# A change to a kernel

A Trainium2 kernel in raw Bass. Each change is traced through the code before it is run; then its result is given, and at the end why.

## The inputs

From the reference program:

~~~python
kernel_name = 'mk_decoder_preln_d1_seqx_r8_3b52e6'
~~~

The reference program's inputs, by name, type and shape:

~~~text
x: float32 [16, 64, 256]
ctx_512: float32 [16, 64, 64]
L0_attn_wq_codes: float32 [256, 2048]
L0_attn_wq_scales: float32 [8, 2048]
L0_attn_bq: float32 [2048]
L0_attn_wk_codes: float32 [256, 2048]
L0_attn_wk_scales: float32 [8, 2048]
L0_attn_bk: float32 [2048]
L0_attn_wv_codes: float32 [256, 2048]
L0_attn_wv_scales: float32 [8, 2048]
L0_attn_bv: float32 [2048]
L0_attn_wo_codes: float32 [2048, 256]
L0_attn_wo_scales: float32 [64, 256]
L0_attn_bo: float32 [256]
L0_xattn_Wq: float32 [2048, 256]
L0_xattn_w_kc_q: float32 [16, 128, 192]
L0_xattn_w_kc_kv: float32 [16, 128, 64]
L0_xattn_W_qr: float32 [16, 192, 64]
L0_xattn_W_kr: float32 [16, 64, 64]
L0_xattn_Wo: float32 [256, 2048]
L0_ffn_Wg: float32 [16, 256]
L0_ffn_W1: float32 [16, 176, 256]
L0_ffn_W3: float32 [16, 176, 256]
L0_ffn_W2: float32 [16, 256, 176]
L0_ffn_Ws1: float32 [352, 256]
L0_ffn_Ws3: float32 [352, 256]
L0_ffn_Ws2: float32 [256, 352]
~~~

## The kernel

This version passes the check below. Parts that the changes do not touch are left out, as marked.

~~~python
from contextlib import ExitStack
import concourse.bass as bass
from concourse import mybir
F = mybir.dt.float32
R = mybir.dt.float32r
ALU = mybir.AluOpType
ACT = mybir.ActivationFunctionType
AX = mybir.AxisListType.X
NT = 8
NH = 16
NU = 18
INV_SQRT_D = 128.0 ** -0.5
PLANS = (((0, 0, 0, 3, 0, 1, 1),) * 4, ((0, 0, 0, 5, 2, 1, 1),) * 4)
EARLY = "r", "ra", "r", "rb", "r", "", "rr", "", "c"
LATER = "rr", "", "r", "", "r", "", "rr"
WARM = 30, 30
class Lane:
    def __init__(self, eng, sem):
        self.eng, self.sem, self.n, self.seen = eng, sem, 0, {}
    def after(self, *events):
        for e in events:
            if e is None:
                continue
            who, sem, v = e
            if self.seen.get(who, 0) < v:
                self.eng.wait_ge(sem, v)
                self.seen[who] = v
        return self.eng
    def mark(self, ins):
        self.n += 1
        ins.then_inc(self.sem, 1)
        return (self.sem.name, self.sem, self.n)
class Bank:
    def __init__(self, ap):
        self.ap, self.read = ap, ()
class Ring:
    def __init__(self, items):
        self.items, self.i = items, 0
    def take(self):
        x = self.items[self.i % len(self.items)]
        self.i += 1
        return x
def program(nc, x, codes, scl, woc, wos, bq, bk, bv, bo, tabs, cks, tri, kvc, wqr, wkr, kckv, wot, wqx,
            kcq, wg, w13, w2, out):
    with ExitStack() as ctx:
        def sem(name):
            return ctx.enter_context(nc.semaphore(name))
        pe = Lane(nc.tensor, sem("s_pe"))
        ac = Lane(nc.scalar, sem("s_act"))
        dv = Lane(nc.vector, sem("s_dve"))
        po = Lane(nc.gpsimd, sem("s_pool"))
        sp = Lane(nc.sync, sem("s_sp"))
        def at(name, offset, shape, dt=F):
            return nc.alloc_sbuf_tensor_at(name, shape, dt, offset=offset)
        dma_sems = {}
        def load(lane, key, dst, src, *free):
            if key not in dma_sems:
                dma_sems[key] = [sem("d_" + key), 0]
            s = dma_sems[key]
            lane.after(*free)
            lane.eng.dma_start(dst, src).then_inc(s[0], 16)
            s[1] += 16
            return ("d_" + key, s[0], s[1])
        ofs = [(nc.sbuf_base + 31) // 32 * 32]
        def keep(name, shape, dt=F):
            n = 4
            for d in shape[1:]:
                n *= d
            n = (n + 31) // 32 * 32
            t = at(name, ofs[0], shape, dt)
            ofs[0] += n
            return t
        xs = keep("xs", [128, NT, 256])
        xTh = keep("xTh", [128, 2, 1024], R)
        xTl = keep("xTl", [128, 2, 1024], R)
# ... lines 76 to 87 left out
        bvl = keep("bvl", [128, NH], R)
        bst = keep("bst", [128, 4, 8])
        half = keep("half", [128, 1])
        rst = keep("rst", [128, 4])
        mx = keep("mx", [128, 16])
        sums = keep("sums", [128, 16])
        rs = keep("rs", [128, 16])
        xh = keep("xh", [128, 4, 256])
        MF = ofs[0]
        raw = [at(f"raw{i}", MF + 12288 * i, [128, 2, 3, 512]) for i in range(2)]
# ... lines 98 to 100 left out
        W = at("W", R1, [128, 2, 3, 2048], R)
# ... lines 102 to 110 left out
        GB = R1 + 30464
# ... lines 112 to 119 left out
        gr = at("gr", GB + 14400, [128, 16])
        g4 = at("g4", GB + 14464, [128, 4])
        gs = at("gs", GB + 14528, [128, 16])
        comb = at("comb", GB + 14592, [128, NT, 16])
        combh = at("combh", GB + 15104, [128, 4, 16])
        assert GB + 15104 + 256 <= R1 + 49152
        R2 = R1 + 49152
        wo = at("wo", R2, [128, NH, 256], R)
        S2 = R2 + 16384
        sclB = at("sclB", S2, [128, 2, 3, 512])
        wor = at("wor", S2 + 12288, [128, 4, 256])
        wob = at("wob", S2 + 16384, [128, 4, 256])
        Mq = at("Mq", S2, [128, 32, 128])
        Mk = at("Mk", S2 + 16384, [128, 8, 128])
        Fk = at("Fk", S2, [128, NH, 64])
        Fo = at("Fo", S2 + 4096, [128, NH, 256])
        Aq = [at(f"Aq{i}", S2 + 7168 * i, [128, 4, 256]) for i in range(2)]
        Akc = [at(f"Akc{i}", S2 + 7168 * i + 4096, [128, 4, 192]) for i in range(2)]
        wgr = at("wgr", R2 + 33280, [128, 2, 128])
        wgh = at("wgh", R2 + 34304, [128, 2, 128], R)
        wgl = at("wgl", R2 + 35328, [128, 2, 128], R)
        R3 = R2 + 36864
        W13 = (R2, R3 + 16384)
        w13r = [at(f"w13r{i}", W13[i], [128, 2, 704]) for i in range(2)]
        w13h = [at(f"w13h{i}", W13[i] + 5632, [128, 2, 704], R) for i in range(2)]
        w13l = [at(f"w13l{i}", W13[i] + 11264, [128, 2, 704], R) for i in range(2)]
        qT = at("qT", R3, [128, 4, 512])
        kT = at("kT", R3 + 8192, [128, 4, 512])
        V = at("V", R3 + 16384, [128, 4, 512])
        Pb = at("Pb", R3 + 24576, [128, 16, 128])
        PT = [at(f"PT{i}", R3 + 32768 + 2048 * i, [128, 512]) for i in range(2)]
        OTh = [at(f"OTh{i}", R3 + 36864 + 2048 * i, [128, 512], R) for i in range(2)]
        OTl = [at(f"OTl{i}", R3 + 40960 + 2048 * i, [128, 512], R) for i in range(2)]
        qP = [at("qP0", R3, [128, 8, 512]), at("qP1", R2 + 16896, [128, 8, 512])]
        tt = [at(f"tt{i}", R3 + 16384 + 2048 * i, [128, 512]) for i in range(4)]
        rp = [at(f"rp{i}", R3 + 24576 + 4096 * i, [128, 2, 512]) for i in range(3)]
        PX = at("PX", R3 + 36864, [128, 2, 8, 64])
        CT = at("CT", R3 + 40960, [128, 8, 128])
        kvr = at("kvr", R3 + 32768, [128, 16, 64])
        kvt = at("kvt", R3 + 36864, [128, 16, 64])
        kvu = sm[:, :].rearrange("p (b d) -> p b d", d=64)
        assert R3 + 45056 <= nc.sbuf_usable_end
        psum = nc.alloc_psum_tensor("psum", [128, 4096], F)
        banks = [Bank(psum[:, 512 * i:512 * i + 512]) for i in range(8)]
        ring = Ring([banks[i] for i in (0, 1, 4, 5)])
        SB = Bank(psum[:, 1024:2048])
        def b3(t2, c):
            return t2.rearrange("p (a c) -> p a c", c=c)
        def f32(ap):
            return ap.bitcast(F)
        e = po.mark(po.eng.memset(ident[:, :], 0.0))
        po.after(e)
        e_id = po.mark(po.eng.affine_select(out=ident[:, :], in_=ident[:, :], compare_op=ALU.not_equal, fill=1.0,
                                            base=0, pattern=[[-1, 128]], channel_multiplier=1))
        e_half = po.mark(po.eng.memset(half[:, :], -0.5))
        e_kvz = [po.mark(po.eng.memset(kv2[:, :, :], 0.0))]
        e_pbz = po.mark(po.eng.memset(Pb[:, :, :], 0.0))
        e_x = [load(sp, "x0", xs[:, 0:4, :], x[:, 0:4, :])]
        e_scl = [None] * 4
        e_wor = [None] * 4
        def load_w(hq, raw_free, scl_free, wo_free):
            e_scl[hq] = []
            for a, b in ((0, 2), (2, 3)):
                ev = load(sp, f"raw{hq % 2}_{a}", raw[hq % 2][:, :, a:b, :], codes[hq][:, :, a:b, :], raw_free)
                for k in range(4):
                    es = load(sp, f"scl_{a}", sclB[32 * k:32 * k + 32, :, a:b, :],
                              scl[hq, k][:, a:b, :].partition_broadcast(32), *(scl_free[a // 2] or ()))
                e_scl[hq].append((a, b, ev, es))
                if a == 0 and hq == 0:
                    e_x.append(load(sp, "x1", xs[:, 4:8, :], x[:, 4:8, :]))
            load(sp, "wor", wor[:, :, :], woc[hq], wo_free)
            for k in range(4):
                ev = load(sp, "wor", wob[32 * k:32 * k + 32, :, :], wos[hq, k].partition_broadcast(32), wo_free)
            e_wor[hq] = ev
        load_w(0, None, (None, None), None)
        load(ac, "cst", bqs[:, :], bq)
        load(ac, "cst", bks[:, :], bk)
        load(ac, "cst", bvs[:, :], bv)
        load(ac, "cst", rowb[:, :], bo.partition_broadcast(128))
        load(ac, "cst", cksb[:, :, :], cks)
        e_cst = load(ac, "cst", tab[:, :, :, :], tabs)
        e_kvr = load(ac, "kvr", kvr[:, :, :], kvc)
        e_w = [None] * 4
        e_wo = [None] * 4
        e_wqk = [None] * 4
        def weights_qk(hq):
            a, b, ev, es = e_scl[hq][0]
            dv.after(ev, es)
            n = 2 if hq == 0 else 1
            e_wqk[hq] = []
            for i in range(n):
                lo, hi = 512 // n * i, 512 // n * (i + 1)
                e_wqk[hq].append(dv.mark(dv.eng.tensor_tensor(
                    W[:, :, a:b, 512 * hq + lo:512 * hq + hi], raw[hq % 2][:, :, a:b, lo:hi],
                    sclB[:, :, a:b, lo:hi], ALU.mult)))
        def weights_vo(hq):
            a, b, ev, es = e_scl[hq][1]
            dv.after(ev, es)
            e_w[hq] = dv.mark(dv.eng.tensor_tensor(
                W[:, :, a:b, 512 * hq:512 * hq + 512], raw[hq % 2][:, :, a:b, :], sclB[:, :, a:b, :], ALU.mult))
            dv.after(e_wor[hq])
            e_wo[hq] = dv.mark(dv.eng.tensor_tensor(wo[:, 4 * hq:4 * hq + 4, :], wor[:, :, :], wob[:, :, :],
                                                    ALU.mult))
        xh_read = [None] * 4
        e_xT = [None] * NT
        e_xh = [None] * NT
        def norm(tiles, ready):
            ev = {}
            for t, r in zip(tiles, ready):
                dv.after(r)
                ev[t] = dv.mark(dv.eng.bn_stats(bst[:, t % 4, 0:6], xs[:, t, :]))
            for t in tiles:
                dv.after(ev[t])
                ev[t] = dv.mark(dv.eng.bn_aggr(bst[:, t % 4, 6:8], bst[:, t % 4, 0:6]))
            for t in tiles:
                dv.after(ev[t])
                ev[t] = dv.mark(dv.eng.tensor_scalar(bst[:, t % 4, 7:8], bst[:, t % 4, 7:8], 1e-5, None, ALU.add))
            for t in tiles:
                po.after(ev[t], e_half)
                ev[t] = po.mark(po.eng.tensor_tensor(rst[:, t % 4:t % 4 + 1], bst[:, t % 4, 7:8], half[:, :],
                                                     ALU.pow))
            for t in tiles:
                i = t % 4
                dv.after(ev[t], xh_read[i])
                e_xh[t] = dv.mark(dv.eng.tensor_scalar(xh[:, i, :], xs[:, t, :], bst[:, i, 6:7], rst[:, i:i + 1],
                                                       ALU.subtract, ALU.mult))
        def norm_turn(t, xT_free=None):
            i = t % 4
            b = ring.take()
            pe.after(e_xh[t], e_id, *b.read)
            pe.eng.transpose(b.ap[:, 0:128], xh[:, i, 0:128], ident[:, :])
            e = pe.mark(pe.eng.transpose(b.ap[:, 128:256], xh[:, i, 128:256], ident[:, :]))
            xh_read[i] = e
            src = b3(b.ap[:, 0:256], 128)
            hi = xTh[:, :, 128 * t:128 * t + 128]
            ac.after(e, xT_free)
            e_hi = ac.mark(ac.eng.activation(hi, src, ACT.Copy))
            dv.after(e_hi)
            e = dv.mark(dv.eng.tensor_tensor(xTl[:, :, 128 * t:128 * t + 128], src, f32(hi), ALU.subtract))
            b.read = (e,)
            e_xT[t] = e
        def norm_turns(tiles):
            for t in tiles:
                norm_turn(t)
            yield
        qk_read = [None]
        v_read = [None] * 4
        e_q = [None] * 4
        e_k = [None] * 4
        e_v = [None] * 4
        e_proj = [None] * 8
        def project_qk(c):
            g, hq = divmod(c, 4)
            pe.after(*[e_xT[4 * g + i] for i in range(4)])
            for h in range(4):
                pe.after(e_wqk[hq][0 if h < 2 else -1])
                for m in range(2):
                    b = ring.take()
                    pe.after(*b.read)
                    n = 0
                    for kt in range(2):
                        for xp in (xTh, xTl):
                            ins = pe.eng.matmul(b.ap, W[:, kt, m, 512 * hq + 128 * h:512 * hq + 128 * h + 128],
                                                xp[:, kt, 512 * g:512 * g + 512], start=(n == 0), stop=(n == 3))
                            n += 1
                    e = pe.mark(ins)
                    i = 4 * hq + h
                    if m == 0 or h < 3:
                        dst, bias, es = (qT, bqs, e_q) if m == 0 else (kT, bks, e_k)
                        ac.after(e, e_cst, qk_read[0])
                        es[h] = ac.mark(ac.eng.activation(dst[:, h, :], b.ap, ACT.Identity, bias=bias[:, i:i + 1]))
                        b.read = (es[h],)
                    else:
                        dv.after(e, e_cst, qk_read[0])
                        e_k[h] = dv.mark(dv.eng.tensor_scalar(kT[:, h, :], b.ap, bks[:, i:i + 1], None, ALU.add))
                        b.read = (e_k[h],)
                yield
        def project_v(c, tiles=range(4)):
            g, hq = divmod(c, 4)
            pe.after(e_w[hq])
            for i in tiles:
                t = 4 * g + i
                b = ring.take()
                pe.after(*b.read)
                n = 0
                for kt in range(2):
                    for xp in (xTh, xTl):
                        ins = pe.eng.matmul(b.ap, xp[:, kt, 128 * t:128 * t + 128],
                                            W[:, kt, 2, 512 * hq:512 * hq + 512], start=(n == 0), stop=(n == 3))
                        n += 1
                e = pe.mark(ins)
                e_proj[c] = e
                if i % 2 == 0:
                    ac.after(e, v_read[i])
                    e_v[i] = ac.mark(ac.eng.activation(V[:, i, :], b.ap, ACT.Copy))
                else:
                    dv.after(e, v_read[i])
                    e_v[i] = dv.mark(dv.eng.tensor_copy(V[:, i, :], b.ap))
                b.read = (e_v[i],)
        sm_read = [None]
        e_exp = [None, None]
        def softmax(e_s, scale):
            ev = []
            for n in range(2):
                s3, m3 = b3(SB.ap[:, 512 * n:512 * n + 512], 64), b3(sm[:, 512 * n:512 * n + 512], 64)
                m = mx[:, 8 * n:8 * n + 8]
                dv.after(e_s)
                e = dv.mark(dv.eng.tensor_reduce(m, s3, AX, ALU.max))
                dv.after(e, sm_read[0])
                ev.append(dv.mark(dv.eng.tensor_tensor(m3, s3, m.unsqueeze(2).to_broadcast([128, 8, 64]),
                                                       ALU.subtract)))
            SB.read = (ev[1],)
            yield
            for n in range(2):
                ac.after(ev[n])
                part = sm[:, 512 * n:512 * n + 512]
                e_exp[n] = ac.mark(ac.eng.activation(part, part, ACT.Exp, scale=scale))
            yield
        def inverse_sums(n):
            g = slice(8 * n, 8 * n + 8)
            dv.after(e_exp[n], sm_read[0])
            e = dv.mark(dv.eng.tensor_reduce(sums[:, g], b3(sm[:, 512 * n:512 * n + 512], 64), AX, ALU.add))
            dv.after(e)
            dv.after(dv.mark(dv.eng.reciprocal(rs[:, g], sums[:, g])))
        def run(*parts):
            parts = list(parts)
            while parts:
                parts = [p for p in parts if next(p, parts) is not parts]
# ... lines 348 to 373 left out
        OB = [banks[6], banks[7]]
        def attend(c, more=None):
            g, hq = divmod(c, 4)
            e_pt, e_ot = [None] * 4, [None] * 4
            def turn(i):
                b = ring.take()
                pe.after(e_pb[i // 2], e_id, *b.read)
                for h in range(4):
                    ins = pe.eng.transpose(b.ap[:, 128 * h:128 * h + 128], Pb[:, 4 * i + h, :], ident[:, :])
                e = pe.mark(ins)
                pb_read[0] = e
                ac.after(e, pt_read[i % 2])
                e_pt[i] = ac.mark(ac.eng.activation(PT[i % 2][:, :], b.ap, ACT.Copy))
                b.read = (e_pt[i],)
            def values(i):
                b = ring.take()
                pe.after(e_pt[i], e_v[i], *b.read)
                for h in range(4):
                    ins = pe.eng.matmul(b.ap[:, 128 * h:128 * h + 128], V[:, i, 128 * h:128 * h + 128],
                                        PT[i % 2][:, 128 * h:128 * h + 128], start=True, stop=True)
                e = pe.mark(ins)
                pt_read[i % 2] = e
                v_read[i] = e
                ac.after(e, ot_read[i % 2])
                e = ac.mark(ac.eng.activation(OTh[i % 2][:, :], b.ap, ACT.Copy))
                dv.after(e)
                e = dv.mark(dv.eng.tensor_tensor(OTl[i % 2][:, :], b.ap, f32(OTh[i % 2][:, :]), ALU.subtract))
                b.read = (e,)
                e_ot[i] = e
            def outs(i):
                b = OB[i // 2]
                pe.after(e_ot[i], e_wo[hq], *b.read)
                dst = b.ap[:, 256 * (i % 2):256 * (i % 2) + 256]
                for h in range(4):
                    for n, part in enumerate((OTh, OTl)):
                        ins = pe.eng.matmul(dst, part[i % 2][:, 128 * h:128 * h + 128], wo[:, 4 * hq + h, :],
                                            start=(hq == 0 and h == 0 and n == 0 and i % 2 == 0),
                                            stop=(hq == 3 and h == 3 and n == 1), skip_group_check=True)
                e = pe.mark(ins)
                ot_read[i % 2] = e
                return e
            for i in range(6):
                if i < 4:
                    turn(i)
                if 1 <= i < 5:
                    values(i - 1)
                    if more:
                        more(i - 1)
                if i >= 2:
                    e = outs(i - 2)
            return e
        def add_rows(g, e_o, bs, also=None):
            out_ = []
            for i in range(4):
                b = bs[i // 2]
                dv.after(e_o, also)
                e = dv.mark(dv.eng.tensor_tensor(xs[:, 4 * g + i, :], b.ap[:, 256 * (i % 2):256 * (i % 2) + 256],
                                                 xs[:, 4 * g + i, :], ALU.add))
                b.read = (e,)
                out_.append(e)
            return out_
        def context():
            po.after(e_kvr, e_cst)
            cb = cksb[:, 0, :].unsqueeze(1).to_broadcast([128, 16, 64])
            po.eng.tensor_tensor(kvt[:, :, :], kvr[:, :, :], cb, ALU.mult)
            for a, b in ((0, 32), (32, 0)):
                e = po.mark(po.eng.tensor_tensor(kvu[:, :, a:a + 32], kvr[:, :, b:b + 32],
                                                 cksb[:, 1, a:a + 32].unsqueeze(1).to_broadcast([128, 16, 32]),
                                                 ALU.mult))
            po.after(e)
            for q in range(2):
                lo, hi = 64 * q, 64 * q + 64
                e = po.mark(po.eng.tensor_tensor(kv2[lo:hi, :, lo:hi], kvt[lo:hi, :, :], kvu[lo:hi, :, :], ALU.add))
                po.after(e)
            sm_read[0] = e
            pt_read[0] = pt_read[1] = e
            ot_read[0] = ot_read[1] = e
            yield
            for q in range(4):
                b = ring.take()
                pe.after(e, e_id, *b.read)
                for i in range(4):
                    ins = pe.eng.transpose(b.ap[:, 128 * i:128 * i + 128], kv2[:, 4 * q + i, :], ident[:, :])
                ac.after(pe.mark(ins))
                ev = ac.mark(ac.eng.activation(kv1[:, 4 * q:4 * q + 4, :], b3(b.ap, 128), ACT.Copy))
                b.read = (ev,)
            yield ev
        def bias_row():
            dv.after(e_cst)
            e = dv.mark(dv.eng.tensor_copy(bvh[:, :], bvs[:, :]))
            dv.after(e)
            e = dv.mark(dv.eng.tensor_tensor(bvl[:, :], bvs[:, :], f32(bvh[:, :]), ALU.subtract))
            b = ring.take()
            pe.after(e, *e_wo, *b.read)
            for h in range(NH):
                for n, part in enumerate((bvh, bvl)):
                    ins = pe.eng.matmul(b.ap[:, 0:256], part[:, h:h + 1].to_broadcast([128, 128]), wo[:, h, :],
                                        start=(h == 0 and n == 0), stop=(h == NH - 1 and n == 1))
            dv.after(pe.mark(ins))
            e = dv.mark(dv.eng.tensor_tensor(rowb[:, :], b.ap[:, 0:256], rowb[:, :], ALU.add))
            b.read = (e,)
            po.after(e, *e_xh)
            return po.mark(po.eng.tensor_tensor(xs[:, :, :], xs[:, :, :],
                                                rowb[:, :].unsqueeze(1).to_broadcast([128, NT, 256]), ALU.add))
        def query_key_blocks(free):
            load(sp, "mw", Mq[:, :, :], wqr, free)
            e = load(sp, "mw", Mk[:, :, :], wkr)
            for q in range(8):
                b = ring.take()
                pe.after(e, *b.read)
                for i in range(4):
                    j = 4 * q + i
                    ins = pe.eng.matmul(b.ap[:, 128 * i:128 * i + 128], Mq[:, j, :], Mk[:, j // 4, :],
                                        start=True, stop=True)
                ep = pe.mark(ins)
                ac.after(ep, e_w[2], e_w[3])
                ev = ac.mark(ac.eng.activation(Mb[:, 4 * q:4 * q + 4, :], b3(b.ap, 128), ACT.Copy))
                b.read = (ev,)
            return ep, ev
        def out_blocks(free):
            load(sp, "fw", Fk[:, :, :], kckv, free)
            e = load(sp, "fw", Fo[:, :, :], wot)
            for q in range(4):
                b = ring.take()
                pe.after(e, *b.read)
                for i in range(4):
                    h = 4 * q + i
                    lo = 64 * (h % 2)
                    ins = pe.eng.matmul(b.ap[lo:lo + 64, 256 * (i // 2):256 * (i // 2) + 256], Fk[:, h, :],
                                        Fo[:, h, :], start=True, stop=True)
                ep = pe.mark(ins)
                ac.after(ep, e_w[3])
                ev = ac.mark(ac.eng.activation(Fb[:, 2 * q:2 * q + 2, :], b3(b.ap, 256), ACT.Copy))
                b.read = (ev,)
            return ep, ev
        e_aw = [None, None]
        def query_weights(free, w_free):
            read = [free, free]
            for q in range(4):
                load(sp, f"aw{q % 2}", Aq[q % 2][:, :, :], wqx[q], read[q % 2])
                e = load(sp, f"aw{q % 2}", Akc[q % 2][:, :, :], kcq[q])
                for i in range(4):
                    h = 4 * q + i
                    b = ring.take()
                    pe.after(e, *b.read)
                    for kt in range(2):
                        ins = pe.eng.matmul(b.ap[:, 192 * kt:192 * kt + 192], Aq[q % 2][:, i, 128 * kt:128 * kt + 128],
                                            Akc[q % 2][:, i, :], start=True, stop=True)
                    ep = pe.mark(ins)
                    for kt in range(2):
                        src = b3(b.ap[:, 192 * kt:192 * kt + 192], 96)
                        ac.after(ep, w_free)
                        ea = ac.mark(ac.eng.activation(Ah[:, kt, :, 96 * h:96 * h + 96], src, ACT.Copy))
                        dv.after(ea)
                    for kt in range(2):
                        src = b3(b.ap[:, 192 * kt:192 * kt + 192], 96)
                        ed = dv.mark(dv.eng.tensor_tensor(Al[:, kt, :, 96 * h:96 * h + 96], src,
                                                          f32(Ah[:, kt, :, 96 * h:96 * h + 96]), ALU.subtract))
                    b.read = (ed,)
                read[q % 2] = ep
                e_aw[:] = ep, ed
                yield
        tt_read = [None] * 4
        rp_read = [None] * 3
        e_rp = [None] * 12
        qp_read = [None, None]
        e_qp = [None, None]
        def rotate(g, j, e_a):
            bl, bh = ring.take(), ring.take()
            for half_, b in ((0, bl), (1, bh)):
                pe.after(e_a, *b.read, *[e_xT[4 * g + i] for i in range(4)])
                n = 0
                for kt in range(2):
                    for w, xp in ((Ah, xTh), (Ah, xTl), (Al, xTh)):
                        ins = pe.eng.matmul(b.ap, w[:, kt, half_, 128 * j:128 * j + 128],
                                            xp[:, kt, 512 * g:512 * g + 512], start=(n == 0), stop=(n == 5))
                        n += 1
                if half_ == 0:
                    e_lo = pe.mark(ins)
                else:
                    e_hi = pe.mark(ins)
            o = rp[j % 3]
            e_t = [None] * 4
            for n, (b, k, e) in enumerate(((bl, 0, e_lo), (bh, 1, e_hi), (bh, 2, e_hi), (bl, 3, e_lo))):
                dv.after(e, e_cst, tt_read[n])
                e_t[n] = dv.mark(dv.eng.tensor_tensor(
                    b3(tt[n][:, :], 64), b3(b.ap, 64),
                    tab[:, j % 3, k, :].unsqueeze(1).to_broadcast([128, 8, 64]), ALU.mult))
            bh.read = (e_t[2],)
            bl.read = (e_t[3],)
            po.after(e_t[1], rp_read[j % 3])
            e = po.mark(po.eng.tensor_tensor(o[:, 0, :], tt[0][:, :], tt[1][:, :], ALU.subtract))
            tt_read[0] = tt_read[1] = e
            po.after(e_t[3])
            e = po.mark(po.eng.tensor_tensor(o[:, 1, :], tt[2][:, :], tt[3][:, :], ALU.add))
            tt_read[2] = tt_read[3] = e
            e_rp[j] = e
        def latent(g, hp, e_m):
            q, pair = divmod(hp, 2)
            j0 = 3 * q + pair
            b = ring.take()
            pe.after(e_m, e_rp[j0], e_rp[j0 + 1], *b.read)
            n = 0
            for kk in range(2):
                for half_ in range(2):
                    ins = pe.eng.matmul(b.ap, Mb[:, 4 * hp + 2 * kk + half_, :], rp[(j0 + kk) % 3][:, half_, :],
# ... lines 580 to 622 left out
        def cross_values(t):
            for q in range(2):
                b = ring.take()
                pe.after(*e_px, *b.read)
                e = pe.mark(pe.eng.matmul(b.ap, kv2[:, 2 * t + q, :], PX[:, q, :, :].rearrange("p h s -> p (h s)"),
                                          start=True, stop=True))
                px_read[0] = e
                dst, src = CT[:, :, 64 * q:64 * q + 64], b3(b.ap, 64)
                ac.after(e, ct_read[0])
                e_ct[q] = ac.mark(ac.eng.activation(dst, src, ACT.Copy))
                b.read = (e_ct[q],)
        def cross_out(t, e_f):
            b = ring.take()
            pe.after(*e_ct, e_f, *b.read)
            for hp in range(8):
                ins = pe.eng.matmul(b.ap[:, 0:256], CT[:, hp, :], Fb[:, hp, :], start=(hp == 0), stop=(hp == 7))
            e = pe.mark(ins)
            ct_read[0] = e
            dv.after(e)
            e = dv.mark(dv.eng.tensor_tensor(xs[:, t, :], b.ap[:, 0:256], xs[:, t, :], ALU.add))
            b.read = (e,)
            norm((t,), (e,))
        NP = NU // 2
        G0, G1, NG = (0, 1, 2, 3), (4, 5, 6, 7), 4
        SEGS = [(p, G) for G in (G0, G1) for p in range(NG)]
        SEGS += [(p, G0 + G1) for p in range(NG, NP)]
        SLOT = [q % 2 for q in range(len(SEGS))]
        NS = len(SEGS)
        e_13r, e_2r, e_13, e_2 = [None] * NS, [None] * NS, [None] * NS, [None] * NS
        read13, read2 = [None] * NS, [None] * NS
        def load13(p, *free):
            e_13r[p] = load(sp, f"w13_{SLOT[p]}", w13r[SLOT[p]][:, :, :], w13[SEGS[p][0]], *free)
        def load2(p, *free):
            e_2r[p] = load(sp, f"w2_{SLOT[p]}", w2r[SLOT[p]][:, :, :], w2[SEGS[p][0]], *free)
        def split(p, read, e_r, raws, his, los, e_out, sub):
            s = SLOT[p]
            older = [read[q] for q in range(p) if SLOT[q] == s][-1:]
            ac.after(e_r[p], e_first, *older)
            e = ac.mark(ac.eng.activation(his[s][:, :, :], raws[s][:, :, :], ACT.Copy))
            sub.after(e)
            e_out[p] = sub.mark(sub.eng.tensor_tensor(los[s][:, :, :], raws[s][:, :, :], f32(his[s][:, :, :]),
                                                      ALU.subtract))
        def split13(p, sub=po):
            split(p, read13, e_13r, w13r, w13h, w13l, e_13, sub)
        def split2(p, sub=po):
            split(p, read2, e_2r, w2r, w2h, w2l, e_2, sub)
        e_comb = [None, None]
        gate_done = [None]
        def route(g, e_g):
# ... lines 672 to 688 left out
            gate_done[0] = ev
            last = [ev]
            def step(ins):
                last[0] = dv.mark(ins)
                dv.after(last[0])
            dv.after(ev)
            src = b3(b.ap, 128)[:, :, 0:16]
            l3, s3, m3 = b3(lg[:, :], 16), b3(sc[:, :], 16), b3(mk2[:, :], 16)
            step(dv.eng.tensor_reduce(g4[:, :], src, AX, ALU.max))
            step(dv.eng.tensor_tensor(l3, src, g4[:, :].unsqueeze(2).to_broadcast([128, 4, 16]), ALU.subtract))
            b.read = (last[0],)
            ac.after(last[0])
            e = ac.mark(ac.eng.activation(lg[:, :], lg[:, :], ACT.Exp))
            dv.after(e)
# ... lines 703 to 738 left out
            if g == 0:
                step(dv.eng.tensor_scalar(combh[:, :, :], comb[:, 0:4, :], 0.5, None, ALU.mult))
            e_comb[g] = last[0]
        hB = Ring([banks[0], banks[1]])
        tB = Ring([banks[2], banks[3]])
# ... lines 744 to 753 left out
                for kt in range(2):
                    for xp, w in ((xTh, w13h), (xTh, w13l), (xTl, w13h)):
                        ins = pe.eng.matmul(b.ap[:, 0:352], xp[:, kt, 128 * t:128 * t + 128],
                                            w[s][:, kt, 352 * u:352 * u + 352], start=(k == 0), stop=(k == 5))
                        k += 1
                e = pe.mark(ins)
                if t == SEGS[q][1][-1] and u == 1:
                    read13[q] = e
                half_ = q < NG
                part = sl[n % 2][:, u, :]
                ac.after(e, sl_read[n % 2])
                if half_:
                    e = ac.mark(ac.eng.activation(part, b.ap[:, 0:176], ACT.Tanh, scale=0.5))
                    dv.after(e)
                    e = dv.mark(dv.eng.scalar_tensor_tensor(out=part, in0=part, scalar=1.0, in1=b.ap[:, 0:176],
                                                            op0=ALU.add, op1=ALU.mult))
                else:
                    e = ac.mark(ac.eng.activation(part, b.ap[:, 0:176], ACT.Silu))
                dv.after(e, gg_read[n % 2])
                dst = gg[n % 2][:, 176 * u:176 * u + 176]
                if p == 0 and half_:
                    e = dv.mark(dv.eng.scalar_tensor_tensor(out=dst, in0=part, scalar=0.5, in1=b.ap[:, 176:352],
                                                            op0=ALU.mult, op1=ALU.mult))
                elif p == 0:
                    e = dv.mark(dv.eng.tensor_tensor(dst, part, b.ap[:, 176:352], ALU.mult))
                else:
                    x_ = 2 * (p - 1) + u
                    dv.after(e_comb[t // 4])
                    e = dv.mark(dv.eng.scalar_tensor_tensor(
                        out=dst, in0=part, scalar=(combh if half_ else comb)[:, t, x_:x_ + 1], in1=b.ap[:, 176:352],
                        op0=ALU.mult, op1=ALU.mult))
                b.read = (e,)
            sl_read[n % 2] = e
            e_gg[n] = e
        def turn_hidden(n):
            b = tB.take()
            pe.after(e_gg[n], e_ggz, *b.read)
            for c in range(3):
                ins = pe.eng.transpose(b.ap[:, 128 * c:128 * c + 128], gg[n % 2][:, 128 * c:128 * c + 128],
                                       ident[:, :])
            e = pe.mark(ins)
            gg_read[n % 2] = e
            ac.after(e, gt_read[n % 2])
            e = ac.mark(ac.eng.activation(gTh[n % 2][:, :], b.ap[:, 0:384], ACT.Copy))
            dv.after(e)
            e = dv.mark(dv.eng.tensor_tensor(gTl[n % 2][:, :], b.ap[:, 0:384], f32(gTh[n % 2][:, :]), ALU.subtract))
            b.read = (e,)
            e_gt[n] = e
        y_open = set()
        last_of = {t: max(q for q in range(NS) if t in SEGS[q][1]) for t in range(NT)}
        def down(n):
            q, t = seq[n]
            s = SLOT[q]
            b = yB[t // 2]
            pe.after(e_gt[n], e_2[q], *b.read)
            first = t // 2 not in y_open
            y_open.add(t // 2)
            dst = b.ap[:, 256 * (t % 2):256 * (t % 2) + 256]
            k = 0
            for c in range(3):
                for gp, w in ((gTh, w2h), (gTh, w2l), (gTl, w2h)):
                    ins = pe.eng.matmul(dst, gp[n % 2][:, 128 * c:128 * c + 128], w[s][:, c, :],
                                        start=(first and k == 0), stop=(q == last_of[t] and k == 8),
                                        skip_group_check=True)
                    k += 1
            e = pe.mark(ins)
            gt_read[n % 2] = e
            if t == SEGS[q][1][-1]:
                read2[q] = e
            if q == last_of[t]:
                e_y[t] = e
        def warm(n):
            pe.after(e_id)
            for _ in range(n):
                ins = pe.eng.transpose(banks[7].ap[:, 0:128], ident[:, :], ident[:, :])
            pe.mark(ins)
        norm(range(4), (e_x[0],) * 4)
        warm(WARM[0])
        for t in range(4):
            norm_turn(t)
        warm(WARM[1])
        weights_qk(0)
        weights_vo(0)
        load_w(1, None, (e_wqk[0], [e_w[0]]), e_wo[0])
        run(project_qk(0))
        kv_steps = context()
        next(kv_steps)
        project_v(0)
        for c in range(8):
            if c < 3:
                weights_qk(c + 1)
            run(scores(c), norm_turns((2 * c + 2, 2 * c + 3) if c in (1, 2) else ()), project_qk(c + 1) if c < 7 else query_weights(e_fp, e_proj[7]))
            if c < 3:
                weights_vo(c + 1)
                if c < 2:
                    load_w(c + 2, e_w[c], (e_wqk[c + 1], [e_w[c + 1]]), e_wo[c + 1])
            e_o = attend(c, (lambda i: project_v(c + 1, (i,))) if c < 7 else None)
            if c == 0:
                e_kv = next(kv_steps)
            if c < 2:
                norm(range(2 * c + 4, 2 * c + 6), (e_x[1],) * 2)
            if c == 3:
                e_rb = bias_row()
                e_x2 = add_rows(0, e_o, OB, e_rb)
                norm(range(4), e_x2)
                e_mp, e_m = query_key_blocks(e_wo[3])
                e_tri = load(sp, "tri", tris[:, :, :], tri, e_rb)
            if c == 4:
                for t in range(4):
                    norm_turn(t, e_proj[3])
                e_fp, e_f = out_blocks(e_mp)
                e_wg = load(sp, "gate", wgr[:, :, :], wg, e_fp)
        e_ap, e_a = e_aw
        e_x2 = add_rows(1, e_o, OB)
        norm(range(4, 8), e_x2)
        ring.items = [banks[i] for i in (0, 1, 4, 5, 6, 7)]
        tt_read = list(v_read)
        qp_read = [qk_read[0], e_ap]
        rp_read = [ot_read[1]] * 3
        px_read[0] = ct_read[0] = ot_read[1]
        load13(0, e_ap, ot_read[1])
        def steps_of(g):
            done = 0
            for j in range(12):
                yield lambda j=j: rotate(g, j, e_a)
                while done < 8 and 3 * (done // 2) + done % 2 + 1 < j:
                    yield lambda hp=done: latent(g, hp, e_m)
                    done += 1
            while done < 8:
                yield lambda hp=done: latent(g, hp, e_m)
                done += 1
        for k, step in enumerate(steps_of(0)):
            step()
            if k in (2, 4, 6, 8):
                norm_turn(4 + k // 2 - 1, e_proj[7])
        def cross(g, fill, after_last, plan):
            def more(n):
                for _ in range(n):
                    step = next(fill, None)
                    if step:
                        step()
            last = None
            for t in range(4 * g, 4 * g + 4):
                k = plan[t % 4]
                for n, _ in enumerate(cross_scores(t, e_kv)):
                    more(k[n])
                cross_turn(t)
                if last is not None:
                    norm_turn(last, after_last())
                more(k[4])
                cross_values(t)
                more(k[5])
                cross_out(t, e_f)
                more(k[6])
                last = t
            while step := next(fill, None):
                step()
            norm_turn(last, after_last())
        e_first = ot_read[1]
        dv.after(e_wg)
        e = dv.mark(dv.eng.tensor_copy(wgh[:, :, :], wgr[:, :, :]))
        dv.after(e)
        e_g = dv.mark(dv.eng.tensor_tensor(wgl[:, :, :], wgr[:, :, :], f32(wgh[:, :, :]), ALU.subtract))
        split13(0)
        cross(0, steps_of(1), lambda: e_qp[0], PLANS[0])
        load2(0, e_qp[1])
        load13(1, e_qp[1])
        load2(1)
        load13(2, e_13[0])
        dv.after(e_qp[1])
        for i in range(2):
            e_ggz = dv.mark(dv.eng.memset(gg[i][:, 352:384], 0.0))
        e_first = e_qp[1]
        e_y = [None] * NT
        seq = [(q, t) for q in range(NS) for t in SEGS[q][1]]
        def prepare(n):
            q, t = seq[n]
            i = SEGS[q][1].index(t)
            if q + 1 >= NS:
                return
            if i == 0 and q >= 1:
                prev = [r for r in range(q) if SLOT[r] == SLOT[q + 1] and e_2[r]][-1]
                if q + 1 != 2:
                    load13(q + 1, e_13[prev])
                load2(q + 1, e_2[prev])
            if i == 1 and q >= 1:
                split13(q + 1)
            if i == 2 and q >= 1:
                split2(q + 1)
        def expert_steps(a, b, extra, parts):
            for n in range(a, b):
                def one(n=n):
                    hidden(n)
                    prepare(n)
                def two(n=n):
                    if n >= 1:
                        turn_hidden(n - 1)
                    if n >= 2:
                        down(n - 2)
                for k, step in enumerate((one, two)):
                    def both(step=step, k=2 * (n - a) + k):
                        step()
                        for letter in (extra[k] if k < len(extra) else ""):
                            parts[letter]()
                    yield both
        hB = Ring([banks[0], banks[1]])
# ... lines 960 to 976 left out
        for t in range(NT):
            dv.after(e_y[t | 1])
            e = dv.mark(dv.eng.tensor_tensor(xs[:, t, :], yB[t // 2].ap[:, 256 * (t % 2):256 * (t % 2) + 256],
                                             xs[:, t, :], ALU.add))
            if t % 2:
                e_out = load(sp, "out", out[:, t - 1:t + 1, :], xs[:, t - 1:t + 1, :], e)
        sp.after(e_out)
def constants():
    import numpy as np
    f = np.float32
    def table(length, dim):
        inv = (f(1.0) / np.power(f(10000.0), np.arange(0, dim, 2, dtype=f) / f(dim))).astype(f)
        a = np.arange(length, dtype=f)[:, None] * inv[None, :]
        return np.repeat(np.sin(a).astype(f), 2, axis=-1), np.repeat(np.cos(a).astype(f), 2, axis=-1)
# ... lines 991 to 1007 left out
def layout(i):
# ... lines 1009 to 1024 left out
    qr, kr = i["L0_xattn_W_qr"], i["L0_xattn_W_kr"]
    wqr = np.zeros((128, 32, 128), f)
    wkr = np.zeros((128, 8, 128), f)
    for hp in range(8):
        for a in range(2):
            h = 2 * hp + a
            wkr[64 * a:64 * a + 64, hp, 64 * a:64 * a + 64] = kr[h].T
            for kk in range(2):
# ... lines 1033 to 1036 left out
                for half in range(2):
                    d = slice(lo - 96 * h + 96 * half, hi - 96 * h + 96 * half)
                    wqr[64 * a:64 * a + 64, 4 * hp + 2 * kk + half, lo - 128 * j:hi - 128 * j] = qr[h, d].T
    r["wqr"], r["wkr"] = wqr, wkr
    r["kckv"] = c(i["L0_xattn_w_kc_kv"].transpose(1, 0, 2))
    r["wot"] = c(i["L0_xattn_Wo"].T.reshape(16, 128, 256).transpose(1, 0, 2))
# ... lines 1043 to 1058 left out
def kernel(**inputs):
# ... lines 1060 to 1066 left out
    for name, a in arrays.items():
        ins[f"in_{name}"] = a
        aps[name] = nc.dram_tensor(f"in_{name}", a.shape, _mybir.dt.from_np(a.dtype), kind="ExternalInput").ap()
    out = nc.dram_tensor("out_0", (128, 8, 256), _mybir.dt.float32, kind="ExternalOutput").ap()
# ... lines 1071 to 1075 left out
~~~

## The check

Each version is built for the chip and then run in the instruction-level simulator with its race detector on. The run must end, and the outputs must be finite and agree with the reference within bounds. A version can fail by a data race, a semaphore race, a deadlock, NaN or inf, wrong values, a read of memory that it has not written, or a refusal by the build. The simulator fills memory that was never written with NaN and refuses most reads of bytes that still belong to an earlier tile.

## Change 1, to the kernel above

~~~diff
--- before.py
+++ after.py
@@ -217,13 +217,13 @@
             dv.after(ev, es)
             e_w[hq] = dv.mark(dv.eng.tensor_tensor(
                 W[:, :, a:b, 512 * hq:512 * hq + 512], raw[hq % 2][:, :, a:b, :], sclB[:, :, a:b, :], ALU.mult))
-            dv.after(e_wor[hq])
-            e_wo[hq] = dv.mark(dv.eng.tensor_tensor(wo[:, 4 * hq:4 * hq + 4, :], wor[:, :, :], wob[:, :, :],
+            po.after(e_wor[hq])
+            e_wo[hq] = po.mark(po.eng.tensor_tensor(wo[:, 4 * hq:4 * hq + 4, :], wor[:, :, :], wob[:, :, :],
                                                     ALU.mult))
         xh_read = [None] * 4
         e_xT = [None] * NT
         e_xh = [None] * NT
-        def norm(tiles, ready):
+        def norm(tiles, ready, last=dv):
             ev = {}
             for t, r in zip(tiles, ready):
                 dv.after(r)
@@ -240,8 +240,8 @@
                                                      ALU.pow))
             for t in tiles:
                 i = t % 4
-                dv.after(ev[t], xh_read[i])
-                e_xh[t] = dv.mark(dv.eng.tensor_scalar(xh[:, i, :], xs[:, t, :], bst[:, i, 6:7], rst[:, i:i + 1],
+                last.after(ev[t], xh_read[i])
+                e_xh[t] = last.mark(last.eng.tensor_scalar(xh[:, i, :], xs[:, t, :], bst[:, i, 6:7], rst[:, i:i + 1],
                                                        ALU.subtract, ALU.mult))
         def norm_turn(t, xT_free=None):
             i = t % 4
@@ -475,8 +475,8 @@
             po.after(e, *e_xh)
             return po.mark(po.eng.tensor_tensor(xs[:, :, :], xs[:, :, :],
                                                 rowb[:, :].unsqueeze(1).to_broadcast([128, NT, 256]), ALU.add))
-        def query_key_blocks(free):
-            load(sp, "mw", Mq[:, :, :], wqr, free)
+        def query_key_blocks(*free):
+            load(sp, "mw", Mq[:, :, :], wqr, *free)
             e = load(sp, "mw", Mk[:, :, :], wkr)
             for q in range(8):
                 b = ring.take()
@@ -851,12 +851,12 @@
             if c == 0:
                 e_kv = next(kv_steps)
             if c < 2:
-                norm(range(2 * c + 4, 2 * c + 6), (e_x[1],) * 2)
+                norm(range(2 * c + 4, 2 * c + 6), (e_x[1],) * 2, po)
             if c == 3:
                 e_rb = bias_row()
                 e_x2 = add_rows(0, e_o, OB, e_rb)
                 norm(range(4), e_x2)
-                e_mp, e_m = query_key_blocks(e_wo[3])
+                e_mp, e_m = query_key_blocks(e_wo[3], e_w[3])
                 e_tri = load(sp, "tri", tris[:, :, :], tri, e_rb)
             if c == 4:
                 for t in range(4):
~~~

### Trace

1. The diff, hunk by hunk.
   - `weights_vo`: the `wor`×`wob`→`wo` product moves from `dv` to `po`. `e_wo[hq]` becomes an `s_pool` event, and the `d_wor` wait moves too.
   - `norm` gains `last=dv`.
   - The final `tensor_scalar` of `norm`, which writes `xh` from `xs`, `bst` and `rst`, runs on `last`.
   - `query_key_blocks(*free)` forwards several events to the `Mq` load.
   - `norm(range(2 * c + 4, 2 * c + 6), ..., po)` for c = 0, 1 puts tiles 4..7 on Pool.
   - The call becomes `query_key_blocks(e_wo[3], e_w[3])`.

2. Legality of the `wo` product. The operands `wor`, `wob` and `wo` are all SBUF, so the rule that GpSimd cannot touch PSUM is not met. `wo` has dtype `R`. Does Pool write that dtype in this kernel already? `split13(p, sub=po)` issues `sub.eng.tensor_tensor(los[s]...)` into `w13l`, also `R`, from fp32 inputs. Same form, so the operand kinds and the rounding to `R` carry over.

3. Who waits for `wo`? `outs` has `pe.after(e_ot[i], e_wo[hq], *b.read)` and `bias_row` has `pe.after(e, *e_wo, *b.read)`. An event is a tuple carrying its own semaphore, so PE now waits on `s_pool`. `Lane.seen` is keyed by semaphore name and holds the largest value. `e_id` was a lower Pool count, so it cannot suppress the later wait.

4. Reuse of `wor` and `wob`. For hq = 0, five DMAs raise `d_wor` to 80, and Pool waits for 80. `load_w(1, ..., e_wo[0])` makes SP wait for Pool's product before the next `wor` DMA; `wob` follows on the same issuing queue behind that wait. For hq = 1 the count is 160, and `load_w(2, ..., e_wo[1])` starts only after Pool has met 160 and read. The last trip ends at 320. No increment of a later batch can fill an earlier wait.

5. Reuse of `raw` and `sclB`. These stay with DVE: `load_w(c + 2, e_w[c], (e_wqk[c + 1], [e_w[c + 1]]), e_wo[c + 1])`. The first `raw` DMA waits for `e_w[c]`, the `scl` parts for `e_wqk[c+1]` and `e_w[c+1]`. None of these leaned on the `wo` product.

6. Where did `e_wo` stand in for DVE order? `Mq` lies at S2 with 32·128·4 = 16384 bytes, covering `sclB` (12288) and `wor` (4096). `Mk` at S2 + 16384 covers `wob`. Formerly `e_wo[3]` followed `e_w[3]` on DVE, so it also covered the `sclB` reads. Now a Pool event says nothing of DVE's last read of `sclB`. The call passes `e_w[3]` as well, and `lane.after(*free)` in `load` waits for both before `Mq`; the `Mk` load is issued behind the same waits. Later users of S2 such as `Fk`, `Fo` and `wgr` wait on `e_mp` or `e_fp`, which follow these.

7. `norm` on Pool, c = 0, tiles 4 and 5, slots 0 and 1. DVE does `bn_stats`, `bn_aggr` and the 1e-5 add, each behind a wait. Pool's pow waits for the add, so the mean in `bst[:, i, 6:7]`, written earlier on DVE behind `dv.after(ev[t])`, is complete as well. Then `last.after(ev[t], xh_read[i])` waits for Pool's own pow. The Trainium skill's GPSIMD page warns that consecutive Pool instructions are not a barrier between cores; here the semaphore wait is present, and `rst` is read on the partitions it was written on. `xs` tiles 4 and 5 were awaited by DVE through `e_x[1]`, and Pool follows DVE.

8. Is `tensor_scalar` legal on Pool? Its tensors and two `[128,1]` scalars are fp32 in SBUF, the two scalars sharing one dtype. Subtract and multiply are ordinary arithmetic. The Trainium skill does not list this instruction form for Pool, so a small build risk remains; no stated constraint is violated.

9. Overwriting `xh`. For c = 0, `xh_read[0]` and `xh_read[1]` are the PE transposes of tiles 0 and 1; for c = 1, slots 2 and 3 carry those of tiles 2 and 3. `norm_turns((4, 5))` runs at c = 1 and `(6, 7)` at c = 2, each with `pe.after(e_xh[t], ...)`, now a Pool event. At c = 3 DVE rewrites slots 0..3 behind `xh_read` of tiles 4..7.

10. Could DVE overwrite `bst` while Pool still reads it? Before the change the `tensor_scalar` read and the rewrite were both on DVE. Slots 0..3 are next written by `norm(range(4), e_x2)` at c = 3. `e_x2` comes from `add_rows(0, e_o, OB, e_rb)`, where DVE waits for `e_rb`; `bias_row` did `po.after(e, *e_xh)` before the instruction behind `e_rb`. Hence all Pool reads of `bst` and `rst`, including the pow reads DVE no longer awaits directly in `norm`, precede the rewrite. For c = 0, 1 the rewritten slots were last read by DVE itself and by Pool's first pows, which DVE awaited.

11. `rst` in the other direction: Pool rewrites `rst[:, 0:1]` for tile 4 while DVE's tile-0 `tensor_scalar` once read it. Pool waits for tile 4's DVE add, which is later than tile 0's scale; moreover that scale led to the tile-0 transpose and to DVE work before this. Ordered. `xs` rewritten by `bias_row` on Pool waits for every `e_xh`, Pool's own included.

12. Deadlock. Pool's order is: pows for tiles 0..3, `wo` product 0, `context()`, then (lines of `scores` left out) product 1, pows and scales for tiles 4, 5, and so on. Product 1 needs batch 1, whose loads wait on `e_wqk[0]`, `e_w[0]` and `e_wo[0]`, all issued earlier. Product 2 needs batch 2, which waits on `e_w[0]`, `e_wqk[1]`, `e_w[1]` and `e_wo[1]`: again earlier. Product 3 is alike. Pool's `xh` scales wait on PE transposes already issued. Every wait points backwards in program order, so no cycle forms.

13. Do values change? The arithmetic is the same fp32 subtract-multiply and multiply. `e_xh[4..7]` and `e_wo` are filled before their readers, and `norm`'s other callers default to `dv`.

14. Weighing up: the riskiest new access is the `Mq` DMA over `sclB`, closed by `query_key_blocks(e_wo[3], e_w[3])`; next is Pool's read of `bst`, closed by `po.after(e, *e_xh)` together with `dv.after(e_o, also)`. The residual doubt is the unseen `scores` lines and the Pool form of `tensor_scalar`. The version is expected to pass.

Verdict before the run: it passes the check (chance of passing: 88 in 100).

### Result

The version passed the check.

## Why change 1 passed

A near version failed with a data race:

~~~text
RaceCondition: Single-core race (core 0)
WRITE(Mq_110) without proper synchronization with prior op READ(sclB_107) which is DVE instruction #83, but this WRITE is only synchronized with DVE instructions through #82. The current op is SDMA packets on HWDGE queue of SP (qSPDynamicHW) engines 0,1,2,3,4,5,6,7,8,9,10,11,12,13,14,15 (#62 on engine 0).
Prior Instruction I-1055 : DVE TensorTensor wait:S[d_scl_0]>=256 out=[dt.float32r@W_76_set+1536:[[12288, 128], [6144, 2], [2048, 2], [1, 512]]] in=[dt.float32@raw1_73_set:[[3072, 128], [1536, 2], [1, 1024]], dt.float32@sclB_107_set:[[3072, 128], [1536, 2], [1, 1024]]] op=AluOpType.mult  update:S[s_dve]++1
[cut]
~~~

From that version to this one:

~~~diff
--- before.py
+++ after.py
@@ -476,6 +476,6 @@
             return po.mark(po.eng.tensor_tensor(xs[:, :, :], xs[:, :, :],
                                                 rowb[:, :].unsqueeze(1).to_broadcast([128, NT, 256]), ALU.add))
-        def query_key_blocks(free):
-            load(sp, "mw", Mq[:, :, :], wqr, free)
+        def query_key_blocks(*free):
+            load(sp, "mw", Mq[:, :, :], wqr, *free)
             e = load(sp, "mw", Mk[:, :, :], wkr)
             for q in range(8):
@@ -857,5 +857,5 @@
                 e_x2 = add_rows(0, e_o, OB, e_rb)
                 norm(range(4), e_x2)
-                e_mp, e_m = query_key_blocks(e_wo[3])
+                e_mp, e_m = query_key_blocks(e_wo[3], e_w[3])
                 e_tri = load(sp, "tri", tris[:, :, :], tri, e_rb)
             if c == 4:
~~~

The weak place was the `Mq` load. `Mq` starts at `S2` and fills 32·128·4 = 16384 bytes: all of `sclB` (12288) and `wor` (4096). DVE reads `sclB` in `weights_qk` and `weights_vo`. Before the change `e_wo[3]` was a DVE event later than both, so waiting for it also covered those reads. With the `wo` product on `po`, `e_wo[3]` counts `s_pool`, and Pool's product waits only for `e_wor[3]`, which says nothing of DVE's last `sclB` reads.

The near version shows this: it passed only `e_wo[3]`, and the message pairs WRITE(Mq) with READ(sclB) by DVE instruction #83, the write being ordered with DVE only through #82. That instruction writes `W` at +1536 = 3·512 and waits for `d_scl_0` at 256 = 4·4·16, so it is the `weights_qk(3)` product. This version's `query_key_blocks(e_wo[3], e_w[3])` with `*free` adds a DVE event later than #83, and `load` waits for it before the DMA.

The rule, from the code and the message: an event proves only the progress of the lane that marked it, and what that lane waited for. The moved `norm` tail is closed by `po.after(e, *e_xh)` and `dv.after(e_o, also)`.

The trace in hindsight. The forecast was right. Step 6 decided it: `Mq` over `sclB`, closed by `e_w[3]`, exactly the pair the near version's message names. Step 10 closed the second risk, the `bst` rewrite against Pool's reads. The recount agrees: `d_wor` gains 80 per batch and ends at 320; 12288 + 4096 = 16384; tiles 4 and 5 use slots 0 and 1. Step 8 left the Pool form of `tensor_scalar` open; the run shows that the builder and simulator accept it, and a chip was not run. Step 12 rested partly on the left-out `scores` lines; the pass shows no deadlock there.

To carry over. When an instruction moves to another engine and its completion event guards a buffer's reuse, list which other reads of the old engine that event covered by order, and check that the reusing DMA now waits for those as well.
